# Reordered Vector-engine work: the last query-statistics pass split in two, and the first trip of the position/output loop peeled and rearranged

A Trainium2 kernel in raw Bass, reviewed for correctness before it was run.

## The reference

~~~python
import numpy as np
import jax
import jax.numpy as jnp
def _softmax(x, axis=-1):
    return jax.nn.softmax(x, axis=axis)
def _gelu(x):
    return jax.nn.gelu(x, approximate=True)
def _silu(x):
    return jax.nn.silu(x)
def _sigmoid(x):
    return jax.nn.sigmoid(x)
def _layernorm(x, axis=-1, eps=1e-05):
    m = jnp.mean(x, axis=axis, keepdims=True)
    v = jnp.var(x, axis=axis, keepdims=True)
    return (x - m) / jnp.sqrt(v + eps)
def _scatter_add(tgt, idx, src, axis=0):
    return tgt.at[idx].add(src)
def _segment_sum(src, seg, n):
    return jax.ops.segment_sum(src, seg, n)
kernel_name = 'mk_conv_preact_d1_conv_nchw256_r2_0708f7'
def setup_inputs(seed: int=0):
    np.random.seed(seed)
    _w = jnp.asarray
    def _rec_inputs():
        import jax
        import jax.numpy as jnp
        _gk = jax.random.key(seed)
        x = 7.22e-05 + 1 * jax.random.normal(jax.random.fold_in(_gk, 1), (32, 128, 32, 32), jnp.float32)
        return x
    x = _rec_inputs()
    def _L0_conv_setup():
        import jax, jax.numpy as jnp
        import numpy as np
        EPS = 1e-05
        def _bn(x, gamma, beta, axes, ch_shape):
            mean = jnp.mean(x, axis=axes, keepdims=True)
            var = jnp.var(x, axis=axes, keepdims=True)
            xn = (x - mean) * jax.lax.rsqrt(var + EPS)
            return xn * gamma.reshape(ch_shape) + beta.reshape(ch_shape)
        key = jax.random.key(seed)
        ks = jax.random.split(key, 5)
        b, d, n1, n2 = (32, 128, 32, 32)
        k_dim, h, v = (16, 4, 32)
        n = n1 * n2
        m = n
        std_kv = 1.0 / np.sqrt(d)
        std_q = 1.0 / np.sqrt(d * k_dim)
        return {'x': jax.random.normal(ks[0], (b, d, n1, n2), jnp.float32), 'Wq': jax.random.normal(ks[1], (k_dim * h, d), jnp.float32) * std_q, 'Wk': jax.random.normal(ks[2], (k_dim, d), jnp.float32) * std_kv, 'Wv': jax.random.normal(ks[3], (v, d), jnp.float32) * std_kv, 'E': jax.random.normal(ks[4], (n, m, k_dim), jnp.float32), 'gamma_v': jnp.ones((m,), jnp.float32), 'beta_v': jnp.zeros((m,), jnp.float32), 'gamma_q': jnp.ones((k_dim,), jnp.float32), 'beta_q': jnp.zeros((k_dim,), jnp.float32)}
    _L0_conv_all = _L0_conv_setup()
    _L0_conv_in = {k: v for k, v in _L0_conv_all.items() if k in ('Wq', 'Wk', 'Wv', 'E', 'gamma_v', 'beta_v', 'gamma_q', 'beta_q')}
    del _L0_conv_all
    return {'x': x, 'L0_conv_Wq': _L0_conv_in['Wq'], 'L0_conv_Wk': _L0_conv_in['Wk'], 'L0_conv_Wv': _L0_conv_in['Wv'], 'L0_conv_E': _L0_conv_in['E'], 'L0_conv_gamma_v': _L0_conv_in['gamma_v'], 'L0_conv_beta_v': _L0_conv_in['beta_v'], 'L0_conv_gamma_q': _L0_conv_in['gamma_q'], 'L0_conv_beta_q': _L0_conv_in['beta_q']}
def reference(x, L0_conv_Wq, L0_conv_Wk, L0_conv_Wv, L0_conv_E, L0_conv_gamma_v, L0_conv_beta_v, L0_conv_gamma_q, L0_conv_beta_q):
    import jax
    import jax.numpy as jnp
    def _L0_conv_ref(x, Wq, Wk, Wv, E, gamma_v, beta_v, gamma_q, beta_q):
        import jax, jax.numpy as jnp
        import numpy as np
        EPS = 1e-05
        def _bn(x, gamma, beta, axes, ch_shape):
            mean = jnp.mean(x, axis=axes, keepdims=True)
            var = jnp.var(x, axis=axes, keepdims=True)
            xn = (x - mean) * jax.lax.rsqrt(var + EPS)
            return xn * gamma.reshape(ch_shape) + beta.reshape(ch_shape)
        b, d, n1, n2 = x.shape
        n = n1 * n2
        k_dim = Wk.shape[0]
        h = Wq.shape[0] // k_dim
        xf = x.reshape(b, n, d)
        keys = xf @ Wk.T
        softmax_keys = jax.nn.softmax(keys, axis=1)
        values = _bn(xf @ Wv.T, gamma_v, beta_v, axes=(0, 2), ch_shape=(1, -1, 1))
        queries = (xf @ Wq.T).reshape(b, n, k_dim, h).transpose(0, 2, 1, 3)
        queries = _bn(queries, gamma_q, beta_q, axes=(0, 2, 3), ch_shape=(1, -1, 1, 1))
        content_lambda = jnp.einsum('bmk,bmv->bkv', softmax_keys, values)
        position_lambdas = jnp.einsum('nmk,bmv->bnkv', E, values)
        content_output = jnp.einsum('bknh,bkv->bhvn', queries, content_lambda)
        position_output = jnp.einsum('bknh,bnkv->bhvn', queries, position_lambdas)
        return (content_output + position_output).reshape(b, d, n1, n2)
    def _gn(v, G=32, eps=1e-05):
        B_, C_, H_, W_ = v.shape
        g = v.reshape(B_, G, C_ // G, H_, W_)
        m = jnp.mean(g, axis=(2, 3, 4), keepdims=True)
        s = jnp.var(g, axis=(2, 3, 4), keepdims=True)
        return ((g - m) / jnp.sqrt(s + eps)).reshape(v.shape)
    def _ln_c(v, eps=1e-06):
        m = jnp.mean(v, axis=1, keepdims=True)
        s = jnp.var(v, axis=1, keepdims=True)
        return (v - m) / jnp.sqrt(s + eps)
    def _ln_t(v, eps=1e-05):
        m = jnp.mean(v, axis=-1, keepdims=True)
        s = jnp.var(v, axis=-1, keepdims=True)
        return (v - m) / jnp.sqrt(s + eps)
    def _to_tokens(v):
        B_, C_, H_, W_ = v.shape
        return v.reshape(B_, C_, H_ * W_).transpose(0, 2, 1)
    def _from_tokens(t, like):
        B_, C_, H_, W_ = like.shape
        return t.transpose(0, 2, 1).reshape(B_, C_, H_, W_)
    x = x + _L0_conv_ref(_gn(x), L0_conv_Wq, L0_conv_Wk, L0_conv_Wv, L0_conv_E, L0_conv_gamma_v, L0_conv_beta_v, L0_conv_gamma_q, L0_conv_beta_q)
    return x
_drawn_inputs = setup_inputs
def setup_inputs(seed=0):
    import zlib
    import numpy as np
    out = dict(_drawn_inputs(seed))
    spreads = {'L0_conv_gamma_v': (1.0, 0.2),
     'L0_conv_beta_v': (0.0, 0.1),
     'L0_conv_gamma_q': (1.0, 0.2),
     'L0_conv_beta_q': (0.0, 0.1)}
    factors = {'L0_conv_Wk': 8.0}
    for name, (base, spread) in spreads.items():
        noise = np.random.default_rng([zlib.crc32(name.encode()), seed]).standard_normal(out[name].shape)
        drawn = base * np.exp(spread * noise) if base else spread * noise
        out[name] = jnp.asarray(drawn.astype(out[name].dtype))
    for name, factor in factors.items():
        out[name] = (out[name] * factor).astype(out[name].dtype)
    return out
~~~

## The kernel before

This version passed the check below.

~~~python
import concourse.bass as bass
from concourse import mybir
from contextlib import ExitStack
def lambda_conv_kernel(nc: bass.Bass, x, Wq, Wk, Wv, E, gamma_v, beta_v, gamma_q, beta_q, out):
    f32 = mybir.dt.float32
    f32r = mybir.dt.float32r
    ALU = mybir.AluOpType
    ACT = mybir.ActivationFunctionType
    AX = mybir.AxisListType
    RMAX = bass.bass_isa.ReduceOp.max
    P = 128
    B, C, H, W = x.shape
    D = C
    J = H * W // D
    N = H * W
    KD = Wk.shape[0]
    NH = Wq.shape[0] // KD
    V = Wv.shape[0]
    A = P // V
    G = B // A
    BV = B * V
    BH = B * NH
    QC, KC = KD * NH, KD
    PC = QC + KC + V
    TN = P // KD
    TILES = N // TN
    HALF = P // 2
    BANK = 512
    BT = 16
    BLOCKS = TILES // BT
    BN = BT * TN
    PAIRS = TILES // 2
    PPB = BT // 2
    GB = 4
    QS = 3
    GN_C = C // 32
    EPS = 1e-5
    ctx = ExitStack()
    def sb(name, shape, dt=f32, stack=ctx):
        return stack.enter_context(nc.sbuf_tensor(name, shape, dt))
    with ctx:
        ident = sb("ident", [P, P])
        group_avg = sb("group_avg", [P, P])
        same_k = sb("same_k", [P, P])
        row_mask = sb("row_mask", [P, TN])
        fold = sb("fold", [P, KD])
        ones = sb("ones", [P, 1])
        inv_p = sb("inv_p", [P, 1])
        eps_t = sb("eps_t", [P, 1])
        sqrt_first = sb("sqrt_first", [P, 1])
        w_rows = sb("w_rows", [PC, D])
        w_cols = sb("w_cols", [D, PC])
        gam_v = sb("gam_v", [P, J])
        bet_v = sb("bet_v", [P, J])
        gam_q = sb("gam_q", [P, 1])
        bet_q = sb("bet_q", [P, 1])
        bn6 = sb("bn6", [P, 2 * GB, 2, 6])
        mv = sb("mv", [P, 2, GB, 2])
        gn_in = sb("gn_in", [P, 2, GB, 2])
        gn_sq = sb("gn_sq", [P, 2, GB])
        gn_out = sb("gn_out", [P, 2, GB, 2])
        gn_var = sb("gn_var", [P, 2, GB])
        gn_std = sb("gn_std", [P, 2, GB])
        gn_rstd = sb("gn_rstd", [P, 2, GB])
        gn_bias = sb("gn_bias", [P, 2, GB])
        v_stats = sb("v_stats", [P, J, A, 6])
        q_stats = sb("q_stats", [P, KD, A, 6])
        v_mv = sb("v_mv", [P, J, 2])
        v_std = sb("v_std", [P, J])
        v_scale = sb("v_scale", [P, J])
        v_tmp = sb("v_tmp", [P, J])
        v_shift = sb("v_shift", [P, J])
        q_mv = sb("q_mv", [P, KD, 2])
        q_in = sb("q_in", [P, 2, TN, KD])
        q_sq = sb("q_sq", [P, KD])
        q_out = sb("q_out", [P, 2])
        q_tmp = sb("q_tmp", [P, 4])
        q_scale = sb("q_scale", [P, 1])
        q_shift = sb("q_shift", [P, 1])
        key_max = sb("key_max", [P, B * KD])
        key_top = sb("key_top", [P, B * KD])
        exp_sum = sb("exp_sum", [P, B * KD])
        inv_sum = sb("inv_sum", [P, B // TN])
        qn = sb("qn", [P, 2, BH])
        e_nat = sb("e_nat", [P, 2, 2 * TN, J * KD])
        e_hi = sb("e_hi", [P, 2, J, TN, KD], f32r)
        e_lo = sb("e_lo", [P, 2, J, TN, KD], f32r)
        keys = sb("keys", [P, J, G, A, KD])
        early = ExitStack()
        x_in = sb("x_in", [P, 2 * GB, J * D], stack=early)
        x_t = sb("x_t", [D, 2, J * C], stack=early)
        early.close()
        v_hi = sb("v_hi", [P, J, BV], f32r)
        v_lo = sb("v_lo", [P, J, BV], f32r)
        early = ExitStack()
        q_nat = sb("q_nat", [P, QS, J, KD, G, NH], stack=early)
        v_nat = sb("v_nat", [P, J, G, A, V], stack=early)
        early.close()
        q_in_blk = sb("q_in_blk", [P, 2 * BT, BH])
        pos = sb("pos", [P, 2, BV])
        q_diag = sb("q_diag", [P, 2, B * NH * TN])
        lam_diag = sb("lam_diag", [P, BV])
        content = sb("content", [P, BV])
        res = sb("res", [P, G * NH, 2 * BN])
        ps_a = ctx.enter_context(nc.psum_tensor("ps_a", [P, 2, BV], f32))
        ps_b = ctx.enter_context(nc.psum_tensor("ps_b", [P, 2, BV], f32))
        q_dram = nc.dram_tensor("q_dram", (C, A, J * KD, G * NH), f32).ap()
        q_ps = ps_b[:, 1, BANK:BANK + 2]
        gn_ps = ps_b[:, 0, 0:2 * GB]
        def sem(name):
            return ctx.enter_context(nc.semaphore(name))
        x_loaded = [sem(f"x_loaded{i}") for i in range(2 * GB)]
        weights_loaded = sem("weights_loaded")
        params_loaded = sem("params_loaded")
        memsets = sem("memsets")
        consts = sem("consts")
        w_transposed = sem("w_transposed")
        w_ready = sem("w_ready")
        same_k_ready = sem("same_k_ready")
        gn_stats = sem("gn_stats")
        gn_summed = sem("gn_summed")
        gn_read = sem("gn_read")
        gn_var_ready = sem("gn_var_ready")
        gn_std_ready = sem("gn_std_ready")
        gn_ready = sem("gn_ready")
        x_normed = sem("x_normed")
        x_transposed = sem("x_transposed")
        xt_ready = sem("xt_ready")
        projected = sem("projected")
        values_read = sem("values_read")
        proj_read = sem("proj_read")
        q_stats_done = sem("q_stats_done")
        q_stored = [sem(f"q_stored{i}") for i in range(QS)]
        dve_step = sem("dve_step")
        v_var_ready = sem("v_var_ready")
        v_std_ready = sem("v_std_ready")
        v_affine = sem("v_affine")
        v_normed = sem("v_normed")
        v_hi_ready = sem("v_hi_ready")
        v_lo_ready = sem("v_lo_ready")
        key_max_ready = sem("key_max_ready")
        key_top_ready = sem("key_top_ready")
        keys_shifted = sem("keys_shifted")
        keys_exp = sem("keys_exp")
        exp_summed = sem("exp_summed")
        q_moments = sem("q_moments")
        q_averaged = sem("q_averaged")
        q_var_ready = sem("q_var_ready")
        q_std_ready = sem("q_std_ready")
        q_affine = sem("q_affine")
        lam_summed = sem("lam_summed")
        lam_zeroed = sem("lam_zeroed")
        lam_masked = sem("lam_masked")
        lam_spread = sem("lam_spread")
        e_loaded = [sem(f"e_loaded{i}") for i in range(2)]
        e_hi_ready = sem("e_hi_ready")
        e_lo_ready = sem("e_lo_ready")
        pos_summed = sem("pos_summed")
        pos_copied = sem("pos_copied")
        pos_ready = sem("pos_ready")
        pool_step = sem("pool_step")
        q_blk_loaded = sem("q_blk_loaded")
        qn_ready = sem("qn_ready")
        q_diag_ready = sem("q_diag_ready")
        queried = sem("queried")
        res_loaded = sem("res_loaded")
        res_added = sem("res_added")
        res_stored = sem("res_stored")
        x_v = x.rearrange("b c y z -> c b (y z)")
        e_v = E.rearrange("n (p j) k -> p n (j k)", j=J)
        x_q = x.rearrange("b (h v) y z -> v (b h) (y z)", v=V)
        out_q = out.rearrange("b (h v) y z -> v (b h) (y z)", v=V)
        q_dram_v = q_dram.rearrange("c a p f -> p (c a) f")
        block = ctx.enter_context(nc.Block())
        @block.sync
        def _(sp):
            def load_x(b, i):
                sp.dma_start(x_in[:, i, :], x_v[:, bass.ds(b, 1), :]).then_inc(x_loaded[i], 16)
            def held(value):
                return value if isinstance(value, int) else sp.snap(value)
            def load_e(n, slot):
                for h in range(2):
                    sp.dma_start(e_nat[:, slot, h * TN:(h + 1) * TN],
                                 e_v[:, bass.ds(n[h], TN), :]).then_inc(e_loaded[slot], 16)
            def load_q(at, to):
                for h in range(2):
                    rows = BT // 2
                    sp.dma_start(q_in_blk[:, bass.ds(to + h * rows, rows), :].rearrange("p c (a f) -> p (c a) f", a=A),
                                 q_dram_v[:, bass.ds((at + h * rows) * A, rows * A), :]).then_inc(q_blk_loaded, 16)
            def load_res(at, col):
                for a in range(A):
                    sp.dma_start(res[a * V:(a + 1) * V, :, bass.ds(col, BN)],
                                 x_q[:, a * G * NH:(a + 1) * G * NH, bass.ds(at, BN)]).then_inc(res_loaded, 16)
            def store_res(at, col):
                for a in range(A):
                    sp.dma_start(out_q[:, a * G * NH:(a + 1) * G * NH, bass.ds(at, BN)],
                                 res[a * V:(a + 1) * V, :, bass.ds(col, BN)]).then_inc(res_stored, 16)
            def store_q(a):
                sp.wait_ge(proj_read, 8 * a + 8)
                sp.dma_start(q_dram[:, a], q_nat[:, a % QS].rearrange("p j k g h -> p (j k) (g h)")
                             ).then_inc(q_stored[a % QS], 16)
            for i in range(GB):
                load_x(i, i)
            sp.dma_start(w_rows[0:QC, :], Wq).then_inc(weights_loaded, 16)
            sp.dma_start(w_rows[QC:QC + KC, :], Wk).then_inc(weights_loaded, 16)
            sp.dma_start(w_rows[QC + KC:PC, :], Wv).then_inc(weights_loaded, 16)
            for i in range(GB, 2 * GB):
                load_x(i, i)
            sp.dma_start(gam_v[:, :], gamma_v.rearrange("(p j) -> p j", j=J)).then_inc(params_loaded, 16)
            sp.dma_start(bet_v[:, :], beta_v.rearrange("(p j) -> p j", j=J)).then_inc(params_loaded, 16)
            for n in range(TN):
                sp.dma_start(gam_q[n * KD:(n + 1) * KD, :], gamma_q.rearrange("(k a) -> k a", a=1)).then_inc(params_loaded, 16)
                sp.dma_start(bet_q[n * KD:(n + 1) * KD, :], beta_q.rearrange("(k a) -> k a", a=1)).then_inc(params_loaded, 16)
            for a in range(A - 1):
                for i in range(G):
                    sp.wait_ge(x_transposed, 8 * a + i + 1)
                    load_x(8 * (a + 1) + i, i)
                    if a > 0 and i == 2:
                        store_q(a - 1)
            load_e((0, TN), 0)
            load_e((2 * TN, 3 * TN), 1)
            store_q(A - 2)
            store_q(A - 1)
            for i in range(QS):
                sp.wait_ge(q_stored[i], 16 * len(range(i, A, QS)))
            sp.wait_ge(q_stats_done, A)
            load_q(0, 0)
            sp.wait_ge(lam_summed, 1)
            load_res(0, 0)
            def e_pair(p, slot):
                n = held(p * 2 * TN), held(p * 2 * TN + TN)
                sp.wait_ge(e_lo_ready, 2 * p - 2)
                load_e(n, slot)
            def loads_of_block(blk):
                first, last = isinstance(blk, int) and blk == 0, isinstance(blk, int) and blk == BLOCKS - 1
                if not first:
                    before, col = held((blk - 1) * BN), held(((blk + 1) % 2) * BN)
                if not last:
                    after, to = held((blk + 1) * BN), held(((blk + 1) % 2) * BN)
                    q_at, q_to = held((blk + 1) * BT), held(((blk + 1) % 2) * BT)
                for p in range(2, PPB + 2):
                    if last and last_pair(p):
                        return
                    e_pair(blk * PPB + p, p % 2)
                    if p == 3 and not first:
                        sp.wait_ge(res_added, blk * BT)
                        store_res(before, col)
                    if p == PPB and not last:
                        sp.wait_ge(qn_ready, blk * BT + (BT - 3))
                        load_q(q_at, q_to)
                if not first:
                    sp.wait_ge(res_stored, blk * (16 * A))
                sp.wait_ge(res_added, blk * BT + (BT - 3))
                load_res(after, to)
            def last_pair(p):
                return (BLOCKS - 1) * PPB + p >= PAIRS
            loads_of_block(0)
            with sp.Fori(1, BLOCKS - 1) as blk:
                loads_of_block(blk)
            loads_of_block(BLOCKS - 1)
            last = BLOCKS - 1
            sp.wait_ge(res_added, TILES)
            store_res(last * BN, last % 2 * BN)
            sp.wait_ge(res_stored, BLOCKS * 16 * A)
        @block.gpsimd
        def _(pool):
            pool.memset(ident[:], 0.0).then_inc(memsets, 1)
            pool.memset(group_avg[:], 1.0 / GN_C).then_inc(memsets, 1)
            pool.memset(row_mask[:], 1.0).then_inc(memsets, 1)
            pool.memset(ones[:], 1.0).then_inc(consts, 1)
            pool.memset(inv_p[:], 1.0 / P).then_inc(consts, 1)
            pool.memset(eps_t[:], EPS).then_inc(consts, 1)
            pool.wait_ge(memsets, 3)
            pool.affine_select(out=ident[:], in_=ident[:], compare_op=ALU.not_equal, fill=1.0, base=0,
                               pattern=[[-1, P]], channel_multiplier=1).then_inc(consts, 1)
            avg_v = group_avg[:].rearrange("p (g i) -> p g i", i=GN_C)
            pool.affine_select(out=avg_v, in_=avg_v, compare_op=ALU.is_ge, fill=0.0, base=0,
                               pattern=[[-GN_C, C // GN_C], [0, GN_C]], channel_multiplier=1).then_inc(memsets, 1)
            pool.affine_select(out=row_mask[:], in_=row_mask[:], compare_op=ALU.is_ge, fill=0.0, base=0,
                               pattern=[[-KD, TN]], channel_multiplier=1).then_inc(memsets, 1)
            pool.wait_ge(memsets, 5)
            pool.affine_select(out=avg_v, in_=avg_v, compare_op=ALU.is_ge, fill=0.0, base=GN_C - 1,
                               pattern=[[GN_C, C // GN_C], [0, GN_C]], channel_multiplier=-1).then_inc(consts, 1)
            pool.affine_select(out=row_mask[:], in_=row_mask[:], compare_op=ALU.is_ge, fill=0.0, base=KD - 1,
                               pattern=[[KD, TN]], channel_multiplier=-1).then_inc(consts, 1)
            def norm_images(grp, par):
                pool.wait_ge(gn_ready, grp + 1)
                for i in range(GB):
                    xi = x_in[:, par * GB + i, :]
                    pool.tensor_scalar(xi, xi, gn_rstd[:, par, i:i + 1], gn_bias[:, par, i:i + 1],
                                       ALU.mult, ALU.add).then_inc(x_normed, 1)
            for grp in range(B // GB):
                norm_images(grp, grp % 2)
            pool.wait_ge(v_affine, 1)
            for j in range(J):
                vj = v_nat[:, j].rearrange("p g a v -> p (g a v)")
                pool.tensor_scalar(vj, vj, v_scale[:, j:j + 1], v_shift[:, j:j + 1],
                                   ALU.mult, ALU.add).then_inc(v_normed, 1)
            pool.wait_ge(key_max_ready, 1)
            pool.partition_all_reduce(key_top[:], key_max[:], P, RMAX).then_inc(key_top_ready, 1)
            for j in range(1, J):
                kj = keys[:, j].rearrange("p g a k -> p (g a k)")
                before = keys[:, 0].rearrange("p g a k -> p (g a k)") if j == 1 else exp_sum[:]
                pool.wait_ge(keys_exp, j + 1)
                if j > 1:
                    pool.wait_ge(pool_step, j - 1)
                pool.tensor_tensor(exp_sum[:], before, kj, ALU.add).then_inc(pool_step if j < J - 1 else exp_summed, 1)
            def diag(t, slot):
                pool.wait_ge(qn_ready, t + 1)
                pool.tensor_tensor(q_diag[:, slot].rearrange("p (q n) -> p q n", n=TN),
                                   qn[:, slot].unsqueeze(2).to_broadcast([P, BH, TN]),
                                   row_mask[:].unsqueeze(1).to_broadcast([P, BH, TN]),
                                   ALU.mult).then_inc(q_diag_ready, 1)
            for i in range(QS):
                pool.wait_ge(q_stored[i], 16 * len(range(i, A, QS)))
            pool.wait_ge(q_stats_done, A)
            pool.memset(lam_diag[:], 0.0).then_inc(lam_zeroed, 1)
            diag(0, 0)
            diag(1, 1)
            with pool.Fori(1, TILES // 2) as p:
                for i in range(2):
                    pool.wait_ge(queried, 2 * p + i - 1)
                    diag(2 * p + i, i)
        @block.scalar
        def _(act):
            act.wait_ge(consts, 3)
            nc.scalar.activation(sqrt_first[:], eps_t[:], ACT.Sqrt)
            act.wait_ge(w_transposed, 1)
            nc.scalar.activation(w_cols[:], ps_a[:, 0, 0:PC], ACT.Copy).then_inc(w_ready, 1)
            def gn_sqrt(grp, par):
                act.wait_ge(gn_var_ready, grp + 1)
                nc.scalar.activation(gn_std[:, par], gn_var[:, par], ACT.Sqrt, bias=eps_t[:]).then_inc(gn_std_ready, 1)
            def read_xt(b, i, first):
                act.wait_ge(x_transposed, b + 1)
                if not (first and i < 2):
                    act.wait_ge(projected, b - 1)
                nc.scalar.activation(x_t[:, i % 2], ps_a[:, i % 2], ACT.Copy).then_inc(xt_ready, 1)
            def read_proj(b, a, i, slot):
                act.wait_ge(projected, b + 1)
                pr = ps_b[:, i % 2].rearrange("p (j f) -> p j f", f=P)
                nc.scalar.activation(v_nat[:, :, i, bass.ds(a, 1), :].rearrange("p j a v -> p j (a v)"),
                                     pr[:, :, QC + KC:PC], ACT.Copy).then_inc(values_read, 1)
                nc.scalar.activation(keys[:, :, i, bass.ds(a, 1), :].rearrange("p j a v -> p j (a v)"),
                                     pr[:, :, QC:QC + KC], ACT.Copy)
                nc.scalar.activation(q_nat[:, slot, :, :, i, :],
                                     pr[:, :, 0:QC].rearrange("p j (k h) -> p j k h", h=NH),
                                     ACT.Copy).then_inc(proj_read, 1)
            gn_sqrt(0, 0)
            for a in range(A):
                if a >= QS:
                    act.wait_ge(q_stored[a % QS], 16 * (a // QS))
                    act.wait_ge(q_stats_done, a - QS + 1)
                for i in range(G):
                    read_xt(8 * a + i, i, a == 0)
                    if i > 0:
                        read_proj(8 * a + i - 1, a, i - 1, a % QS)
                    if i == 2:
                        gn_sqrt(2 * a + 1, 1)
                    if i == 6 and a < A - 1:
                        gn_sqrt(2 * a + 2, 0)
                read_proj(8 * a + G - 1, a, G - 1, a % QS)
            def split_hi(t, slot, off, k):
                nc.scalar.activation(e_hi[:, slot],
                                     e_nat[:, k, off * TN:(off + 1) * TN, :].rearrange("p n (j k) -> p j n k", j=J),
                                     ACT.Copy).then_inc(e_hi_ready, 1)
            act.wait_ge(e_loaded[0], 32)
            split_hi(0, 0, 0, 0)
            split_hi(1, 1, 1, 0)
            act.wait_ge(v_var_ready, 1)
            nc.scalar.activation(v_std[:], v_mv[:, :, 1], ACT.Sqrt, bias=eps_t[:]).then_inc(v_std_ready, 1)
            for j in range(J):
                act.wait_ge(v_normed, j + 1)
                nc.scalar.activation(v_hi[:, j], v_nat[:, j].rearrange("p g a v -> p (g a v)"),
                                     ACT.Copy).then_inc(v_hi_ready, 1)
            def copy_pos(t):
                act.wait_ge(pos_summed, t + 1)
                nc.scalar.activation(pos[:, t], ps_a[:, t], ACT.Copy).then_inc(pos_copied, 1)
            for i in range(QS):
                act.wait_ge(q_stored[i], 16 * len(range(i, A, QS)))
            act.wait_ge(q_stats_done, A)
            copy_pos(0)
            act.wait_ge(e_loaded[1], 32)
            split_hi(2, 0, 0, 1)
            copy_pos(1)
            split_hi(3, 1, 1, 1)
            for j in range(J):
                kj = keys[:, j].rearrange("p g a k -> p (g a k)")
                act.wait_ge(keys_shifted, j + 1)
                nc.scalar.activation(kj, kj, ACT.Exp).then_inc(keys_exp, 1)
            act.wait_ge(q_var_ready, 1)
            nc.scalar.activation(q_tmp[:, 1:2], q_tmp[:, 0:1], ACT.Sqrt, bias=eps_t[:]).then_inc(q_std_ready, 1)
            def norm_q(t, slot, off):
                nc.scalar.activation(qn[:, slot].rearrange("p (g a h) -> p g a h", g=G, a=A),
                                     q_in_blk[:, bass.ds(off, 1), :].rearrange("p o (a g h) -> p (o g) a h", g=G, a=A),
                                     ACT.Identity, bias=q_shift[:], scale=q_scale[:]).then_inc(qn_ready, 1)
            act.wait_ge(q_affine, 1)
            act.wait_ge(q_blk_loaded, 32)
            norm_q(0, 0, 0)
            norm_q(1, 1, 1)
            act.wait_ge(q_diag_ready, 1)
            norm_q(2, 0, 2)
            act.wait_ge(q_diag_ready, 2)
            norm_q(3, 1, 3)
            with act.Fori(1, TILES // 4) as q:
                for i in range(4):
                    t = 4 * q + i
                    if i % 2 == 0:
                        act.wait_ge(e_loaded[i // 2], (q + 1) * 32)
                    act.wait_ge(pos_summed, t - 1)
                    split_hi(t, i % 2, i % 2, i // 2)
                    if i == 0:
                        act.wait_ge(q_blk_loaded, (q // (BT // 4) + 1) * 32)
                    act.wait_ge(q_diag_ready, t - 1)
                    norm_q(t, i % 2, t % (2 * BT))
        @block.vector
        def _(dve):
            steps = [0]
            def link(ins):
                steps[0] += 1
                ins.then_inc(dve_step, 1)
                dve.wait_ge(dve_step, steps[0])
            dve.wait_ge(consts, 6)
            link(nc.vector.tensor_reduce(fold[:], ident[:].rearrange("p (m k) -> p k m", k=KD), AX.X, ALU.add))
            nc.vector.tensor_copy(same_k[:].rearrange("p (m k) -> p m k", k=KD),
                                  fold[:].unsqueeze(1).to_broadcast([P, TN, KD])).then_inc(same_k_ready, 1)
            def gn_moments(grp, par):
                for i in range(GB):
                    s = par * GB + i
                    dve.wait_ge(x_loaded[s], 16 * (grp // 2 + 1))
                    for half in range(2):
                        ins = nc.vector.bn_stats(bn6[:, s, half], x_in[:, s, half * BANK:(half + 1) * BANK])
                    if i == GB - 1:
                        link(ins)
                for i in range(GB):
                    s = par * GB + i
                    ins = nc.vector.bn_aggr(mv[:, par, i], bn6[:, s].rearrange("p a s -> p (a s)"))
                link(ins)
                link(nc.vector.tensor_tensor(gn_sq[:, par], mv[:, par, :, 0], mv[:, par, :, 0], ALU.mult))
                nc.vector.tensor_copy(gn_in[:, par, :, 0], mv[:, par, :, 0])
                nc.vector.tensor_tensor(gn_in[:, par, :, 1], gn_sq[:, par], mv[:, par, :, 1], ALU.add).then_inc(gn_stats, 1)
            def gn_finish(grp, par):
                dve.wait_ge(gn_summed, grp + 1)
                nc.vector.tensor_copy(gn_out[:, par].rearrange("p b s -> p (b s)"), gn_ps).then_inc(gn_read, 1)
                dve.wait_ge(gn_read, grp + 1)
                link(nc.vector.tensor_tensor(gn_sq[:, par], gn_out[:, par, :, 0], gn_out[:, par, :, 0], ALU.mult))
                nc.vector.tensor_tensor(gn_var[:, par], gn_out[:, par, :, 1], gn_sq[:, par], ALU.subtract).then_inc(gn_var_ready, 1)
                dve.wait_ge(gn_std_ready, grp + 1)
                link(nc.vector.reciprocal(gn_rstd[:, par], gn_std[:, par]))
                nc.vector.scalar_tensor_tensor(gn_bias[:, par], gn_out[:, par, :, 0], -1.0, gn_rstd[:, par],
                                               ALU.mult, ALU.mult).then_inc(gn_ready, 1)
            def value_stats(a):
                dve.wait_ge(values_read, 8 * a + 8)
                for j in range(J):
                    ins = nc.vector.bn_stats(v_stats[:, j, a], v_nat[:, j, :, a, :])
                return ins
            def query_stats(a):
                dve.wait_ge(proj_read, 8 * a + 8)
                for k in range(KD):
                    ins = nc.vector.bn_stats(q_stats[:, k, a], q_nat[:, a % QS, :, k].rearrange("p j g h -> p j (g h)"))
                return ins.then_inc(q_stats_done, 1)
            between = {3: lambda: value_stats(0), 4: lambda: query_stats(0), 5: lambda: value_stats(1),
                       7: lambda: (value_stats(2), query_stats(1), query_stats(2))}
            for grp in range(B // GB):
                gn_moments(grp, grp % 2)
                gn_finish(grp, grp % 2)
                if grp in between:
                    between[grp]()
            link(value_stats(A - 1))
            for j in range(J):
                ins = nc.vector.bn_aggr(v_mv[:, j], v_stats[:, j].rearrange("p a s -> p (a s)"))
            ins.then_inc(v_var_ready, 1)
            dve.wait_ge(v_std_ready, 1)
            dve.wait_ge(params_loaded, 16 * (2 + 2 * TN))
            link(nc.vector.reciprocal(v_tmp[:], v_std[:]))
            link(nc.vector.tensor_tensor(v_scale[:], v_tmp[:], gam_v[:], ALU.mult))
            link(nc.vector.tensor_tensor(v_tmp[:], v_mv[:, :, 0], v_scale[:], ALU.mult))
            nc.vector.tensor_tensor(v_shift[:], bet_v[:], v_tmp[:], ALU.subtract).then_inc(v_affine, 1)
            def split_lo(slot, off, k, t):
                dve.wait_ge(e_hi_ready, t + 1)
                nc.vector.tensor_tensor(e_lo[:, slot],
                                        e_nat[:, k, off * TN:(off + 1) * TN, :].rearrange("p n (j k) -> p j n k", j=J),
                                        e_hi[:, slot].bitcast(f32), ALU.subtract).then_inc(e_lo_ready, 1)
            split_lo(0, 0, 0, 0)
            for j in range(J):
                dve.wait_ge(v_hi_ready, j + 1)
                nc.vector.tensor_tensor(v_lo[:, j], v_nat[:, j].rearrange("p g a v -> p (g a v)"),
                                        v_hi[:, j].bitcast(f32), ALU.subtract).then_inc(v_lo_ready, 1)
            split_lo(1, 1, 0, 1)
            nc.vector.tensor_reduce(key_max[:], keys[:].rearrange("p j g a k -> p (g a k) j"), AX.X,
                                    ALU.max).then_inc(key_max_ready, 1)
            query_stats(A - 1)
            split_lo(0, 0, 1, 2)
            dve.wait_ge(key_top_ready, 1)
            for j in range(J):
                kj = keys[:, j].rearrange("p g a k -> p (g a k)")
                nc.vector.tensor_tensor(kj, kj, key_top[:], ALU.subtract).then_inc(keys_shifted, 1)
            dve.wait_ge(q_stats_done, A)
            for k in range(KD):
                ins = nc.vector.bn_aggr(q_mv[:, k], q_stats[:, k].rearrange("p a s -> p (a s)"))
            link(ins)
            link(nc.vector.tensor_tensor(q_sq[:], q_mv[:, :, 0], q_mv[:, :, 0], ALU.mult))
            link(nc.vector.tensor_tensor(q_sq[:], q_sq[:], q_mv[:, :, 1], ALU.add))
            nc.vector.tensor_copy(q_in[:, 0], q_mv[:, :, 0].unsqueeze(1).to_broadcast([P, TN, KD]))
            nc.vector.tensor_copy(q_in[:, 1], q_sq[:].unsqueeze(1).to_broadcast([P, TN, KD])).then_inc(q_moments, 1)
            split_lo(1, 1, 1, 3)
            dve.wait_ge(q_averaged, 1)
            link(nc.vector.tensor_copy(q_out[:], q_ps))
            link(nc.vector.tensor_tensor(q_tmp[:, 2:3], q_out[:, 0:1], q_out[:, 0:1], ALU.mult))
            nc.vector.tensor_tensor(q_tmp[:, 0:1], q_out[:, 1:2], q_tmp[:, 2:3], ALU.subtract).then_inc(q_var_ready, 1)
            dve.wait_ge(q_std_ready, 1)
            link(nc.vector.reciprocal(q_tmp[:, 2:3], q_tmp[:, 1:2]))
            link(nc.vector.tensor_tensor(q_scale[:], q_tmp[:, 2:3], gam_q[:], ALU.mult))
            link(nc.vector.tensor_tensor(q_tmp[:, 3:4], q_out[:, 0:1], q_scale[:], ALU.mult))
            nc.vector.tensor_tensor(q_shift[:], bet_q[:], q_tmp[:, 3:4], ALU.subtract).then_inc(q_affine, 1)
            for i in range(QS):
                dve.wait_ge(q_stored[i], 16 * len(range(i, A, QS)))
            dve.wait_ge(lam_summed, 1)
            link(nc.vector.reciprocal(inv_sum[:], ps_b[:, 1, 0:B // TN]))
            dve.wait_ge(lam_zeroed, 1)
            for g in range(G):
                s, half = g // 2, g % 2
                rows = slice(half * HALF, (half + 1) * HALF)
                nc.vector.scalar_tensor_tensor(
                    lam_diag[rows, g * P:(g + 1) * P].rearrange("p (a v) -> p a v", v=V),
                    ps_b[rows, 0, s * P:(s + 1) * P].rearrange("p (a v) -> p a v", v=V),
                    inv_sum[rows, s:s + 1], row_mask[rows, half * A:(half + 1) * A].unsqueeze(2).to_broadcast([HALF, A, V]),
                    ALU.mult, ALU.mult).then_inc(lam_masked, 1)
            dve.wait_ge(lam_spread, 1)
            link(nc.vector.tensor_copy(content[:], ps_b[:, 1]))
            def read_pos(t, slot):
                dve.wait_ge(pos_summed, t + 1)
                nc.vector.tensor_tensor(pos[:, slot], ps_a[:, slot], content[:], ALU.add).then_inc(pos_ready, 1)
            def add_out(t, slot, off):
                dve.wait_ge(queried, t + 1)
                for a in range(A):
                    rows = slice(a * V, (a + 1) * V)
                    r = res[rows, :, bass.ds(off, TN)].rearrange("v (g h) n -> v g h n", h=NH)
                    ins = nc.vector.tensor_tensor(
                        r, ps_b[rows, slot, 0:G * HALF].rearrange("v (g a h n) -> v g a h n", g=G, a=2, h=NH)[:, :, a % 2],
                        r, ALU.add)
                ins.then_inc(res_added, 1)
            for t in range(2):
                dve.wait_ge(pos_copied, t + 1)
                nc.vector.tensor_tensor(pos[:, t], pos[:, t], content[:], ALU.add).then_inc(pos_ready, 1)
            dve.wait_ge(res_loaded, 16 * A)
            add_out(0, 0, 0)
            with dve.Fori(0, TILES // 4 - 1) as q:
                for i in range(4):
                    t = 4 * q + 2 + i
                    read_pos(t, i % 2)
                    split_lo(i % 2, i % 2, i // 2, t + 2)
                    if i == 3:
                        dve.wait_ge(res_loaded, ((q + 1) // (BT // 4) + 1) * (16 * A))
                    add_out(t - 1, (i + 1) % 2, ((t - 1) % (2 * BT)) * TN)
            read_pos(TILES - 2, 0)
            add_out(TILES - 3, 1, 2 * BN - 3 * TN)
            read_pos(TILES - 1, 1)
            add_out(TILES - 2, 0, 2 * BN - 2 * TN)
            add_out(TILES - 1, 1, 2 * BN - TN)
        @block.tensor
        def _(pe):
            pe.wait_ge(consts, 4)
            pe.wait_ge(weights_loaded, 16 * 3)
            nc.tensor.transpose(ps_a[:, 0, 0:PC], w_rows[:], ident[0:PC, 0:PC]).then_inc(w_transposed, 1)
            pe.wait_ge(consts, 6)
            def gn_average(grp, par, reads):
                pe.wait_ge(gn_stats, grp + 1)
                if reads:
                    pe.wait_ge(proj_read, reads)
                nc.tensor.matmul(gn_ps, group_avg[:], gn_in[:, par].rearrange("p b s -> p (b s)"),
                                 start=True, stop=True).then_inc(gn_summed, 1)
            def transpose_image(b, i):
                pe.wait_ge(x_normed, b + 1)
                if b >= 2:
                    pe.wait_ge(xt_ready, b - 1)
                for j in range(J):
                    ins = nc.tensor.transpose(ps_a[:, i % 2, j * C:(j + 1) * C], x_in[:, i, j * D:(j + 1) * D], ident[:])
                ins.then_inc(x_transposed, 1)
            def project(b, i):
                pe.wait_ge(xt_ready, b + 1)
                if i % GB == 2:
                    pe.wait_ge(gn_read, min(b // GB + 2, B // GB))
                if b >= 2:
                    pe.wait_ge(proj_read, b - 1)
                for j in range(J):
                    ins = nc.tensor.matmul(ps_b[:, i % 2, j * P:j * P + PC], x_t[:, i % 2, j * C:(j + 1) * C], w_cols[:],
                                           start=True, stop=True)
                ins.then_inc(projected, 1)
            gn_average(0, 0, 0)
            pe.wait_ge(gn_read, 1)
            pe.wait_ge(w_ready, 1)
            for a in range(A):
                for i in range(G):
                    b = 8 * a + i
                    transpose_image(b, i)
                    if b > 0:
                        project(b - 1, (i - 1) % G)
                    if i == 2:
                        gn_average(2 * a + 1, 1, b - 1)
                    if i == 6 and a < A - 1:
                        gn_average(2 * a + 2, 0, b - 1)
            project(B - 1, G - 1)
            def sum_tile(t, slot, first=False, half_way=None):
                pe.wait_ge(e_hi_ready, t + 1)
                pe.wait_ge(e_lo_ready, t + 1)
                for j in range(J):
                    if first:
                        pe.wait_ge(v_hi_ready, j + 1)
                    if half_way and j == J // 2:
                        half_way()
                    for n, (e, v) in enumerate(((e_hi, v_hi), (e_lo, v_hi), (e_hi, v_lo))):
                        if first and n == 2:
                            pe.wait_ge(v_lo_ready, j + 1)
                        for half in range(BV // BANK):
                            cols = slice(half * BANK, (half + 1) * BANK)
                            ins = nc.tensor.matmul(ps_a[:, slot, cols], e[:, slot, j].rearrange("p n k -> p (n k)"),
                                                   v[:, j, cols], start=(j == 0 and n == 0), stop=(j == J - 1 and n == 2))
                ins.then_inc(pos_summed, 1)
            def query_tile(t, slot):
                pe.wait_ge(pos_ready, t + 1)
                pe.wait_ge(q_diag_ready, t + 1)
                for g in range(G):
                    for half in range(2):
                        cols = slice(g * P + half * HALF, g * P + (half + 1) * HALF)
                        ins = nc.tensor.matmul(ps_b[half * HALF:(half + 1) * HALF, slot, g * HALF:(g + 1) * HALF],
                                               pos[:, slot, cols], q_diag[:, slot, cols], start=True, stop=True)
                ins.then_inc(queried, 1)
            pe.wait_ge(proj_read, B)
            sum_tile(0, 0, first=True)
            sum_tile(1, 1)
            pe.wait_ge(pos_copied, 1)
            sum_tile(2, 0)
            pe.wait_ge(q_moments, 1)
            for s in range(2):
                ins = nc.tensor.matmul(q_ps[:, s:s + 1], q_in[:, s].rearrange("p n k -> p (n k)"), inv_p[:],
                                       start=True, stop=True)
            ins.then_inc(q_averaged, 1)
            pe.wait_ge(keys_exp, J)
            for s in range(B // TN):
                for j in range(J):
                    for half in range(2):
                        nc.tensor.matmul(ps_b[half * HALF:(half + 1) * HALF, 0, s * P:(s + 1) * P],
                                         keys[:, j, 2 * s + half].rearrange("p a k -> p (a k)"),
                                         v_nat[:, j, 2 * s + half].rearrange("p a v -> p (a v)"),
                                         start=(j == 0), stop=(j == J - 1))
            pe.wait_ge(exp_summed, 1)
            for s in range(B // TN):
                ins = nc.tensor.matmul(ps_b[:, 1, s:s + 1], exp_sum[:, s * P:(s + 1) * P], ones[:], start=True, stop=True)
            ins.then_inc(lam_summed, 1)
            def spread_content():
                pe.wait_ge(same_k_ready, 1)
                pe.wait_ge(q_var_ready, 1)
                pe.wait_ge(lam_masked, G)
                for s in range(B // TN):
                    cols = slice(s * TN * V, (s + 1) * TN * V)
                    ins = nc.tensor.matmul(ps_b[:, 1, cols], same_k[:], lam_diag[:, cols], start=True, stop=True)
                ins.then_inc(lam_spread, 1)
            pe.wait_ge(pos_copied, 2)
            sum_tile(3, 1, half_way=spread_content)
            query_tile(0, 0)
            query_tile(1, 1)
            query_tile(2, 0)
            with pe.Fori(1, TILES // 4) as q:
                for i in range(4):
                    sum_tile(4 * q + i, i % 2)
                    query_tile(4 * q + i - 1, (i + 1) % 2)
            query_tile(TILES - 1, 1)
_INS = ["x", "L0_conv_Wq", "L0_conv_Wk", "L0_conv_Wv", "L0_conv_E", "L0_conv_gamma_v", "L0_conv_beta_v",
        "L0_conv_gamma_q", "L0_conv_beta_q"]
def kernel(**inputs):
    import numpy as _np
    import concourse.bacc as _bacc
    from concourse import mybir as _mybir
    from concourse.bass_utils import run_bass_kernel_spmd as _run
    nc = _bacc.Bacc("TRN2", target_bir_lowering=False, num_devices=1)
    arrays, args = {}, []
    for name in _INS:
        a = _np.ascontiguousarray(inputs[name])
        arrays[f"in_{name}"] = a
        args.append(nc.dram_tensor(f"in_{name}", a.shape, _mybir.dt.from_np(a.dtype), kind="ExternalInput").ap())
    shape = arrays["in_x"].shape
    args.append(nc.dram_tensor("out_dram", shape, _mybir.dt.float32, kind="ExternalOutput").ap())
    lambda_conv_kernel(nc, *args)
    r = _run(nc, [arrays], core_ids=[0])
    return r.results[0]["out_dram"]
~~~

## The change

The change fills idle Vector time and shortens the start of the tile pipeline. Four of the sixteen query statistics of the last image group are computed while GPSIMD normalises the values and ScalarE copies them to `v_hi`, and the other twelve stay in their old place. The first trip of the Vector tile loop is unrolled by hand so that `read_pos(2, 0)` runs as soon as tile 0 has been queried. That hands tile 2 to the tensor engine before the output of tile 0 is added.

~~~diff
--- before.py
+++ after.py
@@ -452,13 +452,15 @@
                 dve.wait_ge(values_read, 8 * a + 8)
                 for j in range(J):
                     ins = nc.vector.bn_stats(v_stats[:, j, a], v_nat[:, j, :, a, :])
                 return ins
-            def query_stats(a):
+            def some_query_stats(a, ks):
                 dve.wait_ge(proj_read, 8 * a + 8)
-                for k in range(KD):
+                for k in ks:
                     ins = nc.vector.bn_stats(q_stats[:, k, a], q_nat[:, a % QS, :, k].rearrange("p j g h -> p j (g h)"))
-                return ins.then_inc(q_stats_done, 1)
+                return ins
+            def query_stats(a, done=0):
+                some_query_stats(a, range(done, KD)).then_inc(q_stats_done, 1)
             between = {3: lambda: value_stats(0), 4: lambda: query_stats(0), 5: lambda: value_stats(1),
                        7: lambda: (value_stats(2), query_stats(1), query_stats(2))}
             for grp in range(B // GB):
                 gn_moments(grp, grp % 2)
@@ -474,8 +476,9 @@
             link(nc.vector.reciprocal(v_tmp[:], v_std[:]))
             link(nc.vector.tensor_tensor(v_scale[:], v_tmp[:], gam_v[:], ALU.mult))
             link(nc.vector.tensor_tensor(v_tmp[:], v_mv[:, :, 0], v_scale[:], ALU.mult))
             nc.vector.tensor_tensor(v_shift[:], bet_v[:], v_tmp[:], ALU.subtract).then_inc(v_affine, 1)
+            some_query_stats(A - 1, range(0, 4))
             def split_lo(slot, off, k, t):
                 dve.wait_ge(e_hi_ready, t + 1)
                 nc.vector.tensor_tensor(e_lo[:, slot],
                                         e_nat[:, k, off * TN:(off + 1) * TN, :].rearrange("p n (j k) -> p j n k", j=J),
@@ -487,9 +490,9 @@
                                         v_hi[:, j].bitcast(f32), ALU.subtract).then_inc(v_lo_ready, 1)
             split_lo(1, 1, 0, 1)
             nc.vector.tensor_reduce(key_max[:], keys[:].rearrange("p j g a k -> p (g a k) j"), AX.X,
                                     ALU.max).then_inc(key_max_ready, 1)
-            query_stats(A - 1)
+            query_stats(A - 1, done=4)
             split_lo(0, 0, 1, 2)
             dve.wait_ge(key_top_ready, 1)
             for j in range(J):
                 kj = keys[:, j].rearrange("p g a k -> p (g a k)")
@@ -542,10 +545,18 @@
             for t in range(2):
                 dve.wait_ge(pos_copied, t + 1)
                 nc.vector.tensor_tensor(pos[:, t], pos[:, t], content[:], ALU.add).then_inc(pos_ready, 1)
             dve.wait_ge(res_loaded, 16 * A)
+            dve.wait_ge(queried, 1)
+            read_pos(2, 0)
             add_out(0, 0, 0)
-            with dve.Fori(0, TILES // 4 - 1) as q:
+            split_lo(0, 0, 0, 4)
+            add_out(1, 1, TN)
+            for i in range(1, 4):
+                read_pos(2 + i, i % 2)
+                split_lo(i % 2, i % 2, i // 2, 4 + i)
+                add_out(1 + i, (i + 1) % 2, (1 + i) * TN)
+            with dve.Fori(1, TILES // 4 - 1) as q:
                 for i in range(4):
                     t = 4 * q + 2 + i
                     read_pos(t, i % 2)
                     split_lo(i % 2, i % 2, i // 2, t + 2)
~~~

## The check

The check is the build for the chip, then a run in the instruction-level simulator with its race detector on. The run must end, and the outputs must be finite and agree with the reference within bounds. The ways it can end:

A. it passes
B. a data race: two accesses to the same memory (SBUF, PSUM or DRAM) that nothing orders, a PSUM bank conflict among them
C. a semaphore race: a wait that different increments can meet, or an increment or clear that is not ordered with a wait and can change what the wait sees
D. deadlock or hang: instructions wait on each other for ever, whether the build finds the cycle, the simulator stops, or the run times out
E. NaN or inf turns up in an output or on the way
F. wrong values: finite, but they differ from the reference by more than the check allows
G. a read of memory that was never written or still holds another tile's data, or an access out of bounds
H. the build refuses the kernel: no space, an operand or instruction that the hardware rules do not allow, or a check of the builder such as low-precision accumulation
I. the chip stops the program with an error

## The review, before the run

Sizes: TILES = 128, TN = 8, G = 8, HALF = 64, A = 4, KD = 16. `add_out(t, slot)` reads `ps_b[rows, slot, 0:512]`. `query_tile(t, slot)` writes the same 512 fp32 columns of that slot, which is exactly one PSUM bank.

**Split statistics: safe**
- `some_query_stats(A - 1, range(0, 4))` waits for `proj_read` 32. ACT reaches that before it waits on `v_var_ready`, so there is no cycle.
- The early part reads `q_nat` slot 3 % 3 = 0. The buffers that alias `q_nat` are filled only after `q_stats_done` reaches A.
- The early part has no increment. The later part covers k = 4..15 and its last instruction raises `q_stats_done`, so the total is still 4 and every `q_stats[:, k, 3]` is written.

**Peeled trip: indices and counts are safe**
- The old q = 0 trip handled t = 2..5 with `split_lo` tiles 4..7 and `add_out` tiles 1..4. The peeled code gives the same slots, `e_nat` halves and offsets, and the loop now starts at q = 1.
- The dropped `res_loaded` wait evaluated to 16 * A at q = 0, and that wait stands in front of the peel.
- `res_added`, `pos_ready` and `e_lo_ready` keep their totals.

**`pos` slot 0: safe.** `read_pos(2, 0)` overwrites what `query_tile(0, 0)` reads. The new `dve.wait_ge(queried, 1)` orders the two.

**`ps_a` slot 0 and `e_lo` slot 0: safe.** `sum_tile(4, 0)` waits for `e_lo_ready` 5, which follows `read_pos(2, 0)` in Vector order. `split_lo(0, 0, 0, 4)` follows the wait for `pos_summed` 3.

**`ps_b` slot 0: not safe, and the place that deserves the least trust.** PE issues `query_tile(0, 0)`, `query_tile(1, 1)` and `query_tile(2, 0)` before its loop. `query_tile(2, 0)` overwrites the result of tile 0. Its only guards are `pe.wait_ge(pos_ready, t + 1)` (value 3) and `pe.wait_ge(q_diag_ready, t + 1)` (value 3). No PE wait names `res_added`.

Before the change, `pos_ready` 3 came from a `read_pos(2, 0)` placed after `add_out(0, 0, 0)`. It therefore also meant that tile 0 had been read out of PSUM. Now the order is `read_pos(2, 0)`, then `add_out(0, 0, 0)`, so `pos_ready` 3 arrives before the four reads of `add_out` have begun.

The other guard does not help. `diag(2, 0)` waits for `queried` 1 and `qn_ready` 3. `qn_ready` 3 depends on `q_diag_ready` 1. Neither chain passes through `add_out(0)`. The first PE wait that does imply it is `e_lo_ready` 5 in `sum_tile(4, 0)`, which comes after `query_tile(2, 0)`.

The timing is close as well. After `queried` 1, Vector spends about 1.2 µs on the 1024-element `read_pos`, then about 1.5 µs or more on four 256-element adds. GPSIMD needs about 2.2 µs for the 1024-element `diag(2)`, while PE runs `query_tile(1, 1)`. PE can be writing the bank while Vector still reads it. The Trainium skill's page "PSUM — Partial Sum Buffer" says that a tensor-engine write and a Vector read of one bank and quadrant together raise a collision, and that the reader mostly gets wrong data.

The other tiles are ordered. `read_pos(3, 1)` follows `add_out(1, 1, TN)`, and in the loop `read_pos(t)` always follows `add_out(t - 2)`.

**Deadlock:** `pos_summed` 3 and `queried` 1 both come from PE work that needs nothing from the moved instructions. `split_lo(…, 4)` needs `e_hi_ready` 5, which rests on `pos_summed` 3 and a load gated by `e_lo_ready` 2. No cycle.

**Build, reads of unwritten memory, numerics:** no new operand shapes or buffers, and the arithmetic is unchanged.

Chances: A 6%, B 88%, C 1%, D 1%, E 0.5%, F 2%, G 0.5%, H 0.5%, I 0.5%.

Forecast: B

## The result

The version failed with a data race.

~~~text
PsumBankConflict: PSUM bank conflict (core 0): PE WRITE(ps_b) and the earlier DVE READ(ps_b) both use PSUM bank 4, partitions 0-31, and nothing orders them: the earlier instruction is DVE instruction #332 and engine PE is only synchronized with DVE instructions through #331. Two engines may not access one 2048-byte PSUM bank within the same 32-partition quadrant at the same time, reads included and whether or not their bytes overlap (here partitions 0-31 on DVE and 0-63 on PE): the bank is one single-ported RAM per partition and the hardware does not arbitrate. On trn2 the NEFF runs to completion and NRT reports TRAINIUM_NC_ERROR_TYPE_PSUM_COLLISION (NRT_EXEC_COMPLETED_WITH_ERR, code 1004), a colliding read can return corrupted data and a colliding Activation or DVE write is mostly dropped; measured for every pairing of a PE write, an Activation read or write and a DVE read or write in one block, clean across quadrants and across banks. Order the two with a semaphore wait, or put them on different banks. (neuron-cc's scheduler fences such pairs, in a pass concourse does not run; Tile serializes the accesses to each PSUM bank.)
Prior Instruction I-1488 : DVE TensorTensor wait:S[queried]>=1 out=[dt.float32@res_set:[[8192, 32], [256, 32], [1, 8]]] in=[dt.float32@ps_b_set:[[2048, 32], [64, 8], [1, 32]], dt.float32@res_set:[[8192, 32], [256, 32], [1, 8]]] op=AluOpType.add 
Current Instruction I-2731 :  PE Matmult wait:S[q_diag_ready]>=3 out=[dt.float32@ps_b_set:[[2048, 64], [1, 64]]] in=[dt.float32@q_diag_set:[[2048, 128], [1, 64]], dt.float32@pos_set:[[2048, 128], [1, 64]]] start_tensor_calc=True stop_tensor_calc=True tile_size=(128, 64) tile_position=(0, 0) 
~~~

## Why

**What the tool names.** The earlier access is DVE instruction #332, a `TensorTensor` with `wait:S[queried]>=1`. It reads 32 partitions of `ps_b` and `res` and writes `res`. That fits the first of the four adds in `add_out(0, 0, 0)`. The later access is a PE `Matmult` with `wait:S[q_diag_ready]>=3`, 64 output partitions and `tile_position=(0, 0)`. It fits the first matmul (g = 0, half = 0) of `query_tile(2, 0)`, which waits for `q_diag_ready` t + 1 = 3.

The bank agrees. `ps_a` holds 2 × 1024 fp32 per partition, which is four 2 KiB banks. If it is laid out first, `ps_b` slot 0 starts at bank 4.

**The missing order.** PE runs `query_tile(0, 0)`, `query_tile(1, 1)` and `query_tile(2, 0)` in a row. The third overwrites slot 0, where tile 0's result lies. Its guards are `pe.wait_ge(pos_ready, t + 1)` and `pe.wait_ge(q_diag_ready, t + 1)`, both 3. No PE wait names `res_added`.

Before the change, the third `pos_ready` increment came from `read_pos(2, 0)` in the first trip of the loop, after `add_out(0, 0, 0)` in Vector order. Reaching 3 therefore also meant that tile 0 had been read out of PSUM.

The change puts these lines in this order:

- `dve.wait_ge(queried, 1)`
- `read_pos(2, 0)`
- `add_out(0, 0, 0)`

Now `pos_ready` reaches 3 before the first of the four adds. The message says the same: PE "is only synchronized with DVE instructions through #331". #331 is the instruction just before the first add, which in code order is `read_pos(2, 0)`.

**The other chain.** `q_diag_ready` 3 comes from `diag(2, 0)`, which waits for `queried` 1 and `qn_ready` 3. `qn_ready` 3 rests on `q_diag_ready` 1. Neither passes through `add_out(0, 0, 0)`. The first PE wait that does cover it is `e_lo_ready` 5 in `sum_tile(4, 0)`, which comes after `query_tile(2, 0)` in PE order.

**What has nothing to do with it.** The split of `query_stats` keeps its counts. Unrolling the first trip is harmless in itself: in the rest of the peel, `read_pos(t, …)` still follows `add_out(t - 2, …)`. `dve.wait_ge(queried, 1)` is needed for `pos` slot 0, which `query_tile(0, 0)` reads and `read_pos(2, 0)` overwrites. It orders PE's read before a Vector write, and says nothing about Vector's read of `ps_b` before PE's next write.

**Repair.** None is shown. The smallest one is `pe.wait_ge(res_added, 1)` directly before `query_tile(2, 0)` (not run). `res_added` is raised by the last of the four adds, so it covers all four reads. It should close no cycle, because `add_out(0, 0, 0)` and the `read_pos(2, 0)` before it themselves wait only for `pos_summed` 3, `queried` 1 and `res_loaded`. The PE work among these is already issued by then. The new order may stay, and PE then waits for the adds but not for a position read behind them.

Putting `add_out(0, 0, 0)` back in front of `read_pos(2, 0)` would restore the old order (not run). By the code, either should remove this report, since each adds the missing order.

**Not settled.** The run stopped at its first report, so it does not show whether a later fault exists. It shows that order is missing, not that the two accesses overlapped in time.

## On a chip

It would do harm wherever the two accesses meet in time: the skill page "PSUM — Partial Sum Buffer" and the tool message both state that such a collision ends with status 1004 and can return wrong data to the reader. By the code, `query_tile(2, 0)` also overwrites the very bytes `add_out(0, 0, 0)` reads, so a late read would add tile 2's result into tile 0's place even without a collision. How often the two would meet on a chip is not shown.

## The review in hindsight

The review was right on both the cause and the letter. The deciding step was to ask what `pos_ready` 3 had stood for before the reordering: "It therefore also meant that tile 0 had been read out of PSUM." It then followed the second guard, `q_diag_ready` 3, back through `diag(2, 0)` and `qn_ready` and found no path through `add_out(0)`. It also named the first PE wait that would cover the reads and placed it after `query_tile(2, 0)`.

The message bears out the core of this: the instruction pair, the `q_diag_ready` wait, and a synchronisation that ends just before the first add. The later cover by `e_lo_ready` 5 rests on the code alone.

It gave the new `queried` wait credit for `pos` slot 0 only, and did not let that stand in for the separate hazard on `ps_b`. Its durations in microseconds are estimates that the run neither confirms nor needs, because the detector judges order.

## What to carry to other kernels

When two instructions on one engine trade places, list every wait elsewhere that is met by the later one's increment, and ask which earlier accesses that increment silently vouched for. A semaphore named for one buffer may be the only thing that frees another, as `pos_ready` did here for a `ps_b` bank. A new wait that protects one buffer in one direction need not restore the order lost on the other. For PSUM, check the order by bank and 32-partition quadrant, reads included.
